# Six stacked masked graph attention layers with residuals and layer normalisation

A Trainium2 kernel in raw Bass, and a series of changes to it. Each change is traced through the code, then its result is given.

The kernel runs 64 groups of two graphs through six attention layers, as one software pipeline over the slots in `SLOTS`. In each slot every engine takes a fixed piece of several groups: `item(i)` picks a layer from 1 to 5 and a group, and `due(i, lead)` picks the group whose layer 0 has reached a given stage. The tensor engine projects, scores and transposes in PSUM banks, ScalarE moves banks out and takes exponentials, VectorE does row minima, reciprocals and statistics, and Pool normalises layer 0 probabilities and applies gamma and beta. Most buffers are small rings, and layer 0 softmax works in four units per group, with one PSUM bank per unit. All order between queues comes from counting semaphores, many of whose expected values are computed by `after`, `after_unit` and `NORM_AT`.

## The inputs

The reference program's inputs, by name, type and shape:

~~~text
x: float32 [128, 128, 256]
adj: int32 [128, 128, 128]
L0_gnn_Wq: float32 [256, 256]
L0_gnn_bq: float32 [256]
L0_gnn_Wk: float32 [256, 256]
L0_gnn_bk: float32 [256]
L0_gnn_Wv: float32 [256, 256]
L0_gnn_bv: float32 [256]
L0_gnn_Wo: float32 [256, 256]
L0_gnn_bo: float32 [256]
L0_gnn_gamma: float32 [256]
L0_gnn_beta: float32 [256]
L1_gnn_Wq: float32 [256, 256]
L1_gnn_Wk: float32 [256, 256]
L1_gnn_Wv: float32 [256, 256]
L1_gnn_Wo: float32 [256, 256]
L1_gnn_bo: float32 [256]
L1_gnn_gamma: float32 [256]
L1_gnn_beta: float32 [256]
L2_gnn_Wq: float32 [2, 128, 256]
L2_gnn_bq: float32 [2, 128]
L2_gnn_Wk: float32 [2, 128, 256]
L2_gnn_bk: float32 [2, 128]
L2_gnn_Wc: float32 [2, 256, 256]
L2_gnn_ln_g: float32 [2, 256]
L2_gnn_ln_b: float32 [2, 256]
L3_gnn_Wq: float32 [2, 128, 256]
L3_gnn_bq: float32 [2, 128]
L3_gnn_Wk: float32 [2, 128, 256]
L3_gnn_bk: float32 [2, 128]
L3_gnn_Wc: float32 [2, 256, 256]
L3_gnn_ln_g: float32 [2, 256]
L3_gnn_ln_b: float32 [2, 256]
~~~

## The kernel

This version passes the check below.

~~~python
from contextlib import ExitStack
import concourse.bass as bass
from concourse import mybir
F32 = mybir.dt.float32
F32R = mybir.dt.float32r
BF16 = mybir.dt.bfloat16
I32 = mybir.dt.int32
ALU = mybir.AluOpType
ACT = mybir.ActivationFunctionType
GRAPHS, N, D = 128, 128, 256
P = 128
KD = D // P
G = 2
S = 4
PASSES = GRAPHS // (G * S)
HEADS = 8
HD = D // HEADS
QUAD = P // HD
QUADS = HEADS // QUAD
LAYERS = 6
EPS = 1e-5
MASKED = 2.0**100
SCALE = [-(HD**-0.5), -(D**-0.5)] + [-(P**-0.5)] * 4
LARGEST = 3.0e38
CHUNKS = [
    [("wq0", D), ("wk0", D), ("wv0", D), ("wo0", D)],
    [("wqT1", D), ("wkT1", D), ("wvT1", D), ("wo1", D)],
    [(f"{m}{layer}", width) for layer in (2, 3) for m, width in (("wqT", P), ("wkT", P), ("wcT", D))],
    [(f"{m}{layer}", width) for layer in (4, 5) for m, width in (("wqT", P), ("wkT", P), ("wcT", D))],
]
CHUNK = KD * sum(width for _, width in CHUNKS[0])
SPLIT = {}
for _name, _width in CHUNKS[0][:3] + [("scores1", D), ("values1", D)] + CHUNKS[2] + CHUNKS[3]:
    SPLIT[_name] = (sum(KD * w for _, w in SPLIT.values()), _width)
SPLIT_COLUMNS = sum(KD * width for _, width in SPLIT.values())
ROWS = ["bv0", "bo0", "bo1"] + [f"{m}{layer}" for layer in range(LAYERS) for m in ("gamma", "beta")]
COLUMN_WIDTHS = {"bq0": KD, "bk0": KD}
COLUMN_WIDTHS |= {f"{m}{layer}": 1 for layer in range(2, LAYERS) for m in ("bq", "bk")}
COLUMNS = {name: sum(list(COLUMN_WIDTHS.values())[:n]) for n, name in enumerate(COLUMN_WIDTHS)}
COLUMN_COUNT = sum(COLUMN_WIDTHS.values())
GROUPS = PASSES * S
PERIOD = LAYERS - 1
STEP = PERIOD - 1
L0_LEAD = 12
FIRST = -L0_LEAD
LAST = PERIOD * (GROUPS - 1) + STEP * (LAYERS - 2) + 3
SLOTS = range(FIRST, LAST + 1)
def item(i):
    layer = 1 if i % PERIOD == 0 else LAYERS - i % PERIOD
    group = (i - STEP * (layer - 1)) // PERIOD
    return (layer, group) if 0 <= group < GROUPS else None
def due(i, lead):
    group, rest = divmod(i + lead, PERIOD)
    return group if rest == 0 and 0 <= group < GROUPS else None
ITEMS = [i for i in SLOTS if item(i)]
NTH = {i: n for n, i in enumerate(ITEMS)}
def after(i):
    return NTH[i] + 1
NORMS = [n for i in SLOTS for n in ([("item", i - 2)] if item(i - 2) else []) +
         ([("group", due(i, 2))] if due(i, 2) is not None else [])]
NORM_AT = {n: at for at, n in enumerate(NORMS)}
def layer_and_group(norm):
    kind, which = norm
    return (0, which) if kind == "group" else item(which)
def late_values(i):
    return i % PERIOD == STEP
def source_of(i):
    layer, group = item(i)
    return ("group", group) if layer == 1 else ("item", i - STEP)
KEPT = [i for i in ITEMS if item(i)[0] > 1]
KEPT_AT = {i: at for at, i in enumerate(KEPT)}
def after_unit(group, j):
    return group * QUAD + j + 1
def gnn_stack(nc: bass.Bass, x_in, xT_in, adj_in, w_in, rows_in, cols_in, eye_in, out):
    ctx = ExitStack()
    def sb(name, shape, dtype=F32):
        return ctx.enter_context(nc.sbuf_tensor(name, [P] + shape, dtype))
    def sem(name):
        return ctx.enter_context(nc.semaphore(name))
    def bank(name):
        return ctx.enter_context(nc.psum_tensor(name, [P, 512], F32))
    with ctx:
        w_hi = sb("w_hi", [SPLIT_COLUMNS], F32R)
        w_lo = sb("w_lo", [SPLIT_COLUMNS], F32R)
        wo0 = sb("wo0", [KD, D])
        rows = sb("rows", [len(ROWS), D])
        cols = sb("cols", [COLUMN_COUNT])
        eye = sb("eye", [P])
        eye16 = sb("eye16", [P], BF16)
        late_weights = sb("late_weights", [CHUNK])
        LOADS = 2
        x0 = sb("x0", [LOADS, G, D])
        x0T = sb("x0T", [LOADS, KD, G, N])
        adj = sb("adj", [LOADS, G, N], I32)
        x0T_hi = sb("x0T_hi", [LOADS, KD, G, N], F32R)
        x0T_lo = sb("x0T_lo", [LOADS, KD, G, N], F32R)
        q0T = sb("q0T", [KD, G, N])
        k0T = sb("k0T", [KD, G, N])
        v0 = sb("v0", [LOADS, G, D])
        probs0 = sb("probs0", [QUAD, G, QUADS, N])
        probs0T = sb("probs0T", [QUAD, G, QUADS, N])
        headsT = sb("headsT", [QUADS, G, N])
        negmax0 = sb("negmax0", [QUAD, G, QUADS])
        total0 = sb("total0", [QUAD, G, QUADS])
        rtotal0 = sb("rtotal0", [QUAD, G, QUADS])
        HELD = 6
        mask = sb("mask", [HELD, G, N], BF16)
        valid = sb("valid", [HELD, G])
        rvalid = sb("rvalid", [HELD, G])
        x = sb("x", [HELD, G, D])
        RING = 2
        xT_hi = sb("xT_hi", [RING, KD, G, N], F32R)
        xT_lo = sb("xT_lo", [RING, KD, G, N], F32R)
        xT = sb("xT", [KD, G, N])
        qT = sb("qT", [KD, G, N])
        kT = sb("kT", [G, N])
        v = sb("v", [RING, G, D])
        probs = sb("probs", [RING, G, N])
        probsT = sb("probsT", [RING, G, N])
        SMALL = 4
        negmax = sb("negmax", [SMALL, G])
        total = sb("total", [SMALL, G])
        rtotal = sb("rtotal", [SMALL, G])
        YS = 4
        y = sb("y", [YS, G, D])
        bn = sb("bn", [YS, G, 6])
        mv = sb("mv", [YS, G, 2])
        var_eps = sb("var_eps", [YS, G])
        rstd = sb("rstd", [YS, G])
        minus_half = sb("minus_half", [G])
        STORES = 2
        x_out = sb("x_out", [STORES, G, D])
        score_bank = bank("score_bank")
        context_bank = bank("context_bank")
        qk_bank = bank("qk_bank")
        value_bank = bank("value_bank")
        unit_bank = [bank(f"unit_bank{j}") for j in range(QUAD)]
        v0_bank, q0_bank, k0_bank, join_bank = unit_bank
        heads_bank = v0_bank
        first_loaded = sem("first_loaded")
        rest_loaded = sem("rest_loaded")
        later_loaded = [sem(f"chunk{chunk}_loaded") for chunk in (2, 3)]
        x0T_loaded = [sem(f"x0T_loaded{ring}") for ring in range(LOADS)]
        x0_loaded = [sem(f"x0_loaded{ring}") for ring in range(LOADS)]
        adj_loaded = [sem(f"adj_loaded{ring}") for ring in range(LOADS)]
        stored = [sem(f"stored{ring}") for ring in range(STORES)]
        consts_ready = sem("consts_ready")
        w0_hi_ready = sem("w0_hi_ready")
        w0_lo_ready = sem("w0_lo_ready")
        wo0_ready = sem("wo0_ready")
        eye16_ready = sem("eye16_ready")
        fused_in_psum = sem("fused_in_psum")
        w1_hi_ready = sem("w1_hi_ready")
        w1_lo_ready = sem("w1_lo_ready")
        later_hi_ready = sem("later_hi_ready")
        later_lo_ready = sem("later_lo_ready")
        x0T_hi_ready = sem("x0T_hi_ready")
        x0T_lo_ready = sem("x0T_lo_ready")
        q0_in_psum = sem("q0_in_psum")
        q0_ready = sem("q0_ready")
        k0_in_psum = sem("k0_in_psum")
        k0_ready = sem("k0_ready")
        v0_in_psum = sem("v0_in_psum")
        v0_ready = sem("v0_ready")
        scores0_in_psum = sem("scores0_in_psum")
        negmax0_ready = sem("negmax0_ready")
        exp0_ready = sem("exp0_ready")
        rtotal0_ready = sem("rtotal0_ready")
        probs0_ready = sem("probs0_ready")
        probs0T_in_psum = sem("probs0T_in_psum")
        probs0T_ready = sem("probs0T_ready")
        headsT_in_psum = sem("headsT_in_psum")
        headsT_ready = sem("headsT_ready")
        join_in_psum = sem("join_in_psum")
        residual0_ready = sem("residual0_ready")
        mask_ready = sem("mask_ready")
        valid_ready = sem("valid_ready")
        xT_in_psum = sem("xT_in_psum")
        xT_hi_ready = sem("xT_hi_ready")
        xT_ready = sem("xT_ready")
        xT_lo_ready = sem("xT_lo_ready")
        qk_in_psum = sem("qk_in_psum")
        qk_ready = sem("qk_ready")
        v_in_psum = sem("v_in_psum")
        v_ready = sem("v_ready")
        scores_in_psum = sem("scores_in_psum")
        negmax_ready = sem("negmax_ready")
        exp_ready = sem("exp_ready")
        rtotal_ready = sem("rtotal_ready")
        kept_ready = sem("kept_ready")
        probsT_in_psum = sem("probsT_in_psum")
        probsT_ready = sem("probsT_ready")
        context_in_psum = sem("context_in_psum")
        y_ready = sem("y_ready")
        stats_ready = sem("stats_ready")
        minus_half_ready = sem("minus_half_ready")
        var_eps_ready = sem("var_eps_ready")
        rstd_ready = sem("rstd_ready")
        z_ready = sem("z_ready")
        zg_ready = sem("zg_ready")
        x_ready = sem("x_ready")
        dve_step = sem("dve_step")
        def split(which, name, kd, lo=0, hi=None):
            at, width = SPLIT[name]
            return which[:, at + kd * width + lo:at + kd * width + (width if hi is None else hi)]
        def row_of_each(name):
            return rows[:, ROWS.index(name):ROWS.index(name) + 1, :].to_broadcast([P, G, D])
        def col(name, ft=0):
            return cols[:, COLUMNS[name] + ft:COLUMNS[name] + ft + 1]
        def by_graph(psum, width):
            return psum[:, 0:G * width].rearrange("p (g n) -> p g n", g=G)
        def flat(t):
            return t.rearrange("p g n -> p (g n)")
        def flat3(t):
            return t.rearrange("p k g n -> p (k g n)")
        def flat_unit(t):
            return t.rearrange("p g q n -> p (g q n)")
        def staged(chunk):
            if chunk == 0:
                return probs0T.ap().rearrange("p j g q n -> p (j g q n)")
            if chunk == 1:
                return probs0.ap().rearrange("p j g q n -> p (j g q n)")
            if chunk == 2:
                return x[:, HELD - 4:].rearrange("p s g d -> p (s g d)")
            return late_weights[:, :]
        def raw(name, kd, lo=0, hi=None):
            for chunk, members in enumerate(CHUNKS):
                at = 0
                for member, width in members:
                    if member == name:
                        return staged(chunk)[:, at + kd * width + lo:at + kd * width + (hi or width)]
                    at += KD * width
        first_columns = KD * 3 * D
        fused_at = [SPLIT["scores1"][0], SPLIT["values1"][0]]
        fused_bank = [score_bank, context_bank]
        later_at = [SPLIT["wqT2"][0], SPLIT["wqT4"][0]]
        def ring(i):
            return NTH[i] % RING
        def small(i):
            return NTH[i] % SMALL
        def held(i):
            return item(i)[1] % HELD
        block = ctx.enter_context(nc.Block())
        @block.sync
        def _(sp):
            def load_chunk(chunk, semaphore):
                sp.dma_start(staged(chunk), w_in[:, chunk * CHUNK:(chunk + 1) * CHUNK]).then_inc(semaphore, 16)
            def load_x0T(group):
                r = group % LOADS
                sp.dma_start(x0T[:, r], xT_in[group // S][:, group % S]).then_inc(x0T_loaded[r], 16)
            def load_x0(group):
                r = group % LOADS
                sp.dma_start(x0[:, r], x_in[group // S][:, group % S]).then_inc(x0_loaded[r], 16)
            def load_adj(group):
                r = group % LOADS
                sp.dma_start(adj[:, r], adj_in[group // S][:, group % S]).then_inc(adj_loaded[r], 16)
            def store(group):
                sp.wait_ge(x_ready, NORM_AT["item", PERIOD * group + STEP * (LAYERS - 2)] + 1)
                sp.dma_start(out[group // S][:, group % S], x_out[:, group % STORES]).then_inc(stored[group % STORES], 16)
            sp.dma_start(cols[:, :], cols_in).then_inc(first_loaded, 16)
            load_chunk(0, first_loaded)
            load_x0T(0)
            load_chunk(1, rest_loaded)
            sp.dma_start(rows[:, :, :], rows_in.partition_broadcast(P)).then_inc(rest_loaded, 16)
            sp.dma_start(eye[:, :], eye_in).then_inc(rest_loaded, 16)
            load_adj(0)
            load_x0T(1)
            load_chunk(2, later_loaded[0])
            load_x0(0)
            load_chunk(3, later_loaded[1])
            load_adj(1)
            load_x0(1)
            for i in SLOTS:
                if (group := due(i, 12)) is not None and group + LOADS < GROUPS:
                    sp.wait_ge(x0T_lo_ready, group + 1)
                    load_x0T(group + LOADS)
                if (group := due(i, 8)) is not None and group + LOADS < GROUPS:
                    sp.wait_ge(mask_ready, group + 1)
                    load_adj(group + LOADS)
                if (group := due(i, 2)) is not None and group + LOADS < GROUPS:
                    sp.wait_ge(y_ready, G * (NORM_AT["group", group] + 1))
                    load_x0(group + LOADS)
                if item(i - 2) and item(i - 2)[0] == LAYERS - 1:
                    store(item(i - 2)[1])
            for ring_stored in stored:
                sp.wait_ge(ring_stored, 16 * GROUPS // STORES)
        @block.tensor
        def _(pe):
            def project(psum, hi, lo, parts):
                for n, (name, at) in enumerate(parts):
                    halves = ((w_lo, hi), (w_hi, hi), (w_hi, lo))
                    for kd in range(KD):
                        for w, xT_half in halves:
                            mm = pe.matmul(psum[:, n * G * N:(n + 1) * G * N], split(w, name, kd, at, at + P),
                                           flat(xT_half[:, kd]), start=kd == 0 and w is w_lo,
                                           stop=kd == KD - 1 and xT_half is lo)
                return mm
            def values(psum, hi, lo, name, g):
                for kd in range(KD):
                    for w, xT_half in ((w_lo, hi), (w_hi, hi), (w_hi, lo)):
                        mm = pe.matmul(psum[:, g * D:(g + 1) * D], xT_half[:, kd, g], split(w, name, kd),
                                       start=kd == 0 and w is w_lo, stop=kd == KD - 1 and xT_half is lo)
                return mm
            def project_v0(group):
                r = group % LOADS
                pe.wait_ge(x0T_lo_ready, group + 1)
                if group > 0:
                    pe.wait_ge(probs0T_ready, after_unit(group - 1, 0))
                for g in range(G):
                    mm = values(v0_bank, x0T_hi[:, r], x0T_lo[:, r], "wv0", g)
                mm.then_inc(v0_in_psum, 1)
            def project_q0(group):
                r = group % LOADS
                if group > 0:
                    pe.wait_ge(probs0T_ready, after_unit(group - 1, 1))
                project(q0_bank, x0T_hi[:, r], x0T_lo[:, r], [("wq0", 0), ("wq0", P)]).then_inc(q0_in_psum, 1)
            def project_k0(group):
                r = group % LOADS
                if group > 0:
                    pe.wait_ge(probs0T_ready, after_unit(group - 1, 2))
                project(k0_bank, x0T_hi[:, r], x0T_lo[:, r], [("wk0", 0), ("wk0", P)]).then_inc(k0_in_psum, 1)
            def score0(group):
                pe.wait_ge(v0_ready, group + 1)
                pe.wait_ge(q0_ready, group + 1)
                pe.wait_ge(k0_ready, group + 1)
                if group > 0:
                    pe.wait_ge(headsT_ready, group)
                    pe.wait_ge(y_ready, G * (NORM_AT["group", group - 1] + 1))
                pe.wait_ge(mask_ready, group + 1)
                for j in range(QUAD):
                    pe.matmul(unit_bank[j][:, :], eye16[:, :],
                              mask[:, group % HELD].unsqueeze(2).to_broadcast([P, G, QUADS, N]),
                              start=True, stop=False)
                for g in range(G):
                    for quad in range(QUADS):
                        for j in range(QUAD):
                            r = j * HD
                            mm = pe.matmul(unit_bank[j][:, (g * QUADS + quad) * N:(g * QUADS + quad + 1) * N],
                                           q0T[r:r + HD, quad, g], k0T[r:r + HD, quad, g], start=False,
                                           stop=g == G - 1 and quad == QUADS - 1,
                                           tile_position=(r, 0))
                mm.then_inc(scores0_in_psum, 1)
            def transpose_probs0(group, j):
                pe.wait_ge(probs0_ready, after_unit(group, j))
                for g in range(G):
                    for quad in range(QUADS):
                        t = pe.transpose(unit_bank[j][:, (g * QUADS + quad) * N:(g * QUADS + quad + 1) * N],
                                         probs0[:, j, g, quad], eye[:, :])
                t.then_inc(probs0T_in_psum, 1)
            def heads0(group):
                pe.wait_ge(probs0T_ready, after_unit(group, QUAD - 1))
                pe.wait_ge(v0_ready, min(group + 2, GROUPS))
                for g in range(G):
                    for quad in range(QUADS):
                        for j in range(QUAD):
                            r, head = j * HD, quad * QUAD + j
                            mm = pe.matmul(heads_bank[r:r + HD, (quad * G + g) * N:(quad * G + g + 1) * N],
                                           v0[:, group % LOADS, g, head * HD:(head + 1) * HD], probs0T[:, j, g, quad],
                                           start=True, stop=True, tile_position=(0, r))
                mm.then_inc(headsT_in_psum, 1)
            def join_heads(group):
                pe.wait_ge(headsT_ready, group + 1)
                for g in range(G):
                    for kd in range(KD):
                        mm = pe.matmul(join_bank[:, g * D:(g + 1) * D], headsT[:, kd, g], wo0[:, kd],
                                       start=kd == 0, stop=kd == KD - 1)
                mm.then_inc(join_in_psum, 1)
            def fuse_layer1():
                pe.wait_ge(rest_loaded, 48)
                for psum, left, right in zip(fused_bank, ("wqT1", "wvT1"), ("wkT1", "wo1")):
                    for ft in range(KD):
                        for kd in range(KD):
                            mm = pe.matmul(psum[:, ft * D:(ft + 1) * D], raw(left, kd, ft * P, ft * P + P),
                                           raw(right, kd), start=kd == 0, stop=kd == KD - 1)
                    mm.then_inc(fused_in_psum, 1)
            def transpose_x(i):
                layer, group = item(i)
                pe.wait_ge(x_ready, NORM_AT[source_of(i)] + 1)
                if NTH[i] > 0:
                    pe.wait_ge(qk_ready, NTH[i])
                for kd in range(KD):
                    for g in range(G):
                        t = pe.transpose(qk_bank[:, (kd * G + g) * N:(kd * G + g + 1) * N],
                                         x[:, group % HELD, g, kd * P:(kd + 1) * P], eye[:, :])
                t.then_inc(xT_in_psum, 1)
            def project_qk(i):
                layer, group = item(i)
                parts = [("scores1", 0), ("scores1", P)] if layer == 1 else [(f"wqT{layer}", 0), (f"wkT{layer}", 0)]
                pe.wait_ge(xT_lo_ready, after(i))
                project(qk_bank, xT_hi[:, ring(i)], xT_lo[:, ring(i)], parts).then_inc(qk_in_psum, 1)
            def project_v(i, g):
                layer, group = item(i)
                if g == 0 and NTH[i] > 0:
                    pe.wait_ge(v_ready, NTH[i])
                mm = values(value_bank, xT_hi[:, ring(i)], xT_lo[:, ring(i)],
                            "values1" if layer == 1 else f"wcT{layer}", g)
                if g == G - 1:
                    mm.then_inc(v_in_psum, 1)
            def score(i):
                layer, group = item(i)
                pe.wait_ge(qk_ready, after(i))
                if NTH[i] > 0:
                    pe.wait_ge(probsT_ready, NTH[i])
                pe.matmul(score_bank[:, 0:G * N], eye16[:, :], flat(mask[:, group % HELD]), start=True, stop=False)
                for g in range(G):
                    if layer == 1:
                        for kd in range(KD):
                            mm = pe.matmul(score_bank[:, g * N:(g + 1) * N], qT[:, kd, g], xT[:, kd, g],
                                           start=False, stop=g == G - 1 and kd == KD - 1)
                    else:
                        mm = pe.matmul(score_bank[:, g * N:(g + 1) * N], qT[:, 0, g], kT[:, g],
                                       start=False, stop=g == G - 1)
                mm.then_inc(scores_in_psum, 1)
            def transpose_probs(i):
                pe.wait_ge(exp_ready, after(i))
                for g in range(G):
                    t = pe.transpose(score_bank[:, g * N:(g + 1) * N], probs[:, ring(i), g], eye[:, :])
                t.then_inc(probsT_in_psum, 1)
            def context(i):
                pe.wait_ge(probsT_ready, after(i))
                pe.wait_ge(v_ready, after(i))
                if NTH[i] > 0:
                    pe.wait_ge(y_ready, G * (NORM_AT["item", ITEMS[NTH[i] - 1]] + 1))
                for g in range(G):
                    mm = pe.matmul(context_bank[:, g * D:(g + 1) * D], probsT[:, ring(i), g], v[:, ring(i), g],
                                   start=True, stop=True)
                mm.then_inc(context_in_psum, 1)
            pe.wait_ge(w0_lo_ready, 1)
            pe.wait_ge(eye16_ready, 1)
            for i in SLOTS:
                if i == 0:
                    pe.wait_ge(w1_lo_ready, 2)
                if i in (STEP, 3 * STEP):
                    pe.wait_ge(later_lo_ready, 1 if i == STEP else 2)
                if item(i - 1):
                    score(i - 1)
                if item(i - 1) and late_values(i - 1):
                    project_v(i - 1, 1)
                if (group := due(i, 6)) is not None:
                    score0(group)
                if (group := due(i, 4)) is not None:
                    transpose_probs0(group, 1)
                if (group := due(i, 8)) is not None:
                    project_q0(group)
                if (group := due(i, 7)) is not None:
                    project_k0(group)
                if item(i - 2):
                    context(i - 2)
                if item(i):
                    project_qk(i)
                if (group := due(i, 9)) is not None:
                    project_v0(group)
                if (group := due(i, 3)) is not None:
                    transpose_probs0(group, 3)
                if (group := due(i, 2)) is not None:
                    join_heads(group)
                if item(i - 1):
                    transpose_probs(i - 1)
                if item(i):
                    project_v(i, 0)
                if item(i) and not late_values(i):
                    project_v(i, 1)
                if (group := due(i, 5)) is not None:
                    transpose_probs0(group, 0)
                if (group := due(i, 4)) is not None:
                    transpose_probs0(group, 2)
                if (group := due(i, 3)) is not None:
                    heads0(group)
                if item(i + 1):
                    transpose_x(i + 1)
                if i == -7:
                    fuse_layer1()
        @block.scalar
        def _(act):
            act.preload_act_table_set("natural_log_exp_and_others")
            def split_x0T(group):
                r = group % LOADS
                act.wait_ge(x0T_loaded[r], 16 * (group // LOADS + 1))
                act.copy(flat3(x0T_hi[:, r]), flat3(x0T[:, r])).then_inc(x0T_hi_ready, 1)
            def move_q0(group):
                act.wait_ge(q0_in_psum, group + 1)
                for ft in range(KD):
                    m = act.activation(flat(q0T[:, ft]), q0_bank[:, ft * G * N:(ft + 1) * G * N], ACT.Identity,
                                       bias=col("bq0", ft), scale=SCALE[0])
                m.then_inc(q0_ready, 1)
            def move_k0(group):
                act.wait_ge(k0_in_psum, group + 1)
                for ft in range(KD):
                    m = act.activation(flat(k0T[:, ft]), k0_bank[:, ft * G * N:(ft + 1) * G * N], ACT.Identity,
                                       bias=col("bk0", ft))
                m.then_inc(k0_ready, 1)
            def exp0(group, j):
                act.wait_ge(negmax0_ready, after_unit(group, j))
                for g in range(G):
                    for quad in range(QUADS):
                        at = (g * QUADS + quad) * N
                        e = act.activation(probs0[:, j, g, quad], unit_bank[j][:, at:at + N], ACT.Exp, scale=-1.0,
                                           bias=negmax0[:, j, g, quad:quad + 1],
                                           accum_out=total0[:, j, g, quad:quad + 1])
                e.then_inc(exp0_ready, 1)
            def move_probs0T(group, j):
                act.wait_ge(probs0T_in_psum, after_unit(group, j))
                act.copy(flat_unit(probs0T[:, j]), unit_bank[j][:, :]).then_inc(probs0T_ready, 1)
            def move_headsT(group):
                act.wait_ge(headsT_in_psum, group + 1)
                act.copy(flat3(headsT[:, :]), heads_bank[:, :]).then_inc(headsT_ready, 1)
            def split_hi(i):
                layer, group = item(i)
                act.wait_ge(xT_in_psum, after(i))
                if NTH[i] >= RING:
                    act.wait_ge(v_in_psum, after(i) - RING)
                act.copy(flat3(xT_hi[:, ring(i)]), qk_bank[:, :]).then_inc(xT_hi_ready, 1)
                if layer == 1:
                    act.copy(flat3(xT[:, :]), qk_bank[:, :]).then_inc(xT_ready, 1)
            def move_qk(i):
                layer, group = item(i)
                act.wait_ge(qk_in_psum, after(i))
                if layer == 1:
                    m = act.activation(flat3(qT[:, :]), qk_bank[:, :], ACT.Copy, scale=SCALE[1])
                else:
                    act.activation(flat(qT[:, 0]), qk_bank[:, 0:G * N], ACT.Identity, bias=col(f"bq{layer}"),
                                   scale=SCALE[layer])
                    m = act.activation(flat(kT[:, :]), qk_bank[:, G * N:2 * G * N], ACT.Identity,
                                       bias=col(f"bk{layer}"))
                m.then_inc(qk_ready, 1)
            def move_v(i):
                act.wait_ge(v_in_psum, after(i))
                act.copy(flat(v[:, ring(i)]), value_bank[:, :]).then_inc(v_ready, 1)
            def softmax(i):
                act.wait_ge(negmax_ready, after(i))
                for g in range(G):
                    e = act.activation(probs[:, ring(i), g], score_bank[:, g * N:(g + 1) * N], ACT.Exp, scale=-1.0,
                                       bias=negmax[:, small(i), g:g + 1], accum_out=total[:, small(i), g:g + 1])
                e.then_inc(exp_ready, 1)
            def move_probsT(i):
                act.wait_ge(probsT_in_psum, after(i))
                act.copy(flat(probsT[:, ring(i)]), score_bank[:, 0:G * N]).then_inc(probsT_ready, 1)
            act.wait_ge(first_loaded, 32)
            act.copy(w_hi[:, 0:first_columns], staged(0)[:, 0:first_columns]).then_inc(w0_hi_ready, 1)
            for kd in range(KD):
                m = act.copy(wo0[:, kd], raw("wo0", kd))
            m.then_inc(wo0_ready, 1)
            def split_fused(n):
                act.wait_ge(fused_in_psum, n + 1)
                act.copy(w_hi[:, fused_at[n]:fused_at[n] + KD * D], fused_bank[n][:, :]).then_inc(w1_hi_ready, 1)
            def split_later(n):
                act.wait_ge(later_loaded[n], 16)
                act.copy(w_hi[:, later_at[n]:later_at[n] + CHUNK], staged(2 + n)).then_inc(later_hi_ready, 1)
            act.wait_ge(consts_ready, 1)
            for i in SLOTS:
                if item(i):
                    split_hi(i)
                if item(i - 1) and item(i - 1)[0] != 1 and not late_values(i - 1):
                    move_v(i - 1)
                if (group := due(i, 4)) is not None:
                    move_probs0T(group, 0)
                if (group := due(i, 3)) is not None:
                    move_probs0T(group, 2)
                if (group := due(i, 2)) is not None:
                    move_headsT(group)
                if (group := due(i, 12)) is not None:
                    split_x0T(group)
                if item(i - 1):
                    softmax(i - 1)
                if (group := due(i, 6)) is not None:
                    exp0(group, 0)
                if (group := due(i, 5)) is not None:
                    exp0(group, 1)
                if (group := due(i, 4)) is not None:
                    move_probs0T(group, 1)
                    exp0(group, 3)
                if (group := due(i, 8)) is not None:
                    move_q0(group)
                if (group := due(i, 7)) is not None:
                    move_k0(group)
                if item(i - 1) and late_values(i - 1):
                    move_v(i - 1)
                if item(i):
                    move_qk(i)
                if item(i - 1):
                    move_probsT(i - 1)
                if (group := due(i, 5)) is not None:
                    exp0(group, 2)
                if (group := due(i, 3)) is not None:
                    move_probs0T(group, 3)
                if i == -7:
                    split_fused(0)
                    split_fused(1)
                if i in (-5, -4):
                    split_later(i + 5)
        @block.vector
        def _(dve):
            steps = [0]
            def note(instruction):
                steps[0] += 1
                instruction.then_inc(dve_step, 1)
                return steps[0]
            def split_weight(at, columns, source):
                return dve.tensor_tensor(w_lo[:, at:at + columns], source, w_hi[:, at:at + columns].bitcast(F32),
                                         ALU.subtract)
            def move_v0(group):
                dve.wait_ge(v0_in_psum, group + 1)
                dve.tensor_tensor(v0[:, group % LOADS], by_graph(v0_bank, D), row_of_each("bv0"),
                                  ALU.add).then_inc(v0_ready, 1)
            def make_mask(group):
                r = group % LOADS
                dve.wait_ge(adj_loaded[r], 16 * (group // LOADS + 1))
                dve.tensor_scalar(mask[:, group % HELD], adj[:, r], 0.0, MASKED, ALU.is_equal,
                                  ALU.mult).then_inc(mask_ready, 1)
            def row_max0(group, j):
                dve.wait_ge(scores0_in_psum, group + 1)
                dve.tensor_reduce(negmax0[:, j].rearrange("p g q -> p (g q)"),
                                  unit_bank[j][:, :].rearrange("p (t n) -> p t n", n=N),
                                  mybir.AxisListType.X, ALU.min).then_inc(negmax0_ready, 1)
            def find_valid(group):
                h = group % HELD
                dve.wait_ge(negmax0_ready, after_unit(group, 0))
                done = note(dve.tensor_scalar(valid[:, h], negmax0[:, 0, :, 0], 0.5 * MASKED, None, ALU.is_lt))
                dve.wait_ge(dve_step, done)
                dve.reciprocal(rvalid[:, h], valid[:, h]).then_inc(valid_ready, 1)
            def reciprocal0(group, j):
                dve.wait_ge(exp0_ready, after_unit(group, j))
                dve.reciprocal(rtotal0[:, j], total0[:, j]).then_inc(rtotal0_ready, 1)
            def reciprocal_total(i):
                dve.wait_ge(exp_ready, after(i))
                dve.reciprocal(rtotal[:, small(i)], total[:, small(i)]).then_inc(rtotal_ready, 1)
            def split_lo(i):
                layer, group = item(i)
                if layer == 1:
                    dve.wait_ge(xT_ready, group + 1)
                else:
                    dve.wait_ge(xT_hi_ready, after(i))
                dve.tensor_tensor(flat3(xT_lo[:, ring(i)]), qk_bank[:, :], flat3(xT_hi[:, ring(i)]).bitcast(F32),
                                  ALU.subtract).then_inc(xT_lo_ready, 1)
            def row_max(i):
                dve.wait_ge(scores_in_psum, after(i))
                dve.tensor_reduce(negmax[:, small(i)], by_graph(score_bank, N), mybir.AxisListType.X,
                                  ALU.min).then_inc(negmax_ready, 1)
            def move_v1(i):
                dve.wait_ge(v_in_psum, after(i))
                dve.tensor_tensor(v[:, ring(i)], by_graph(value_bank, D), row_of_each("bo1"),
                                  ALU.add).then_inc(v_ready, 1)
            def add_residual(norm):
                layer, group = layer_and_group(norm)
                at = NORM_AT[norm]
                r = at % YS
                if layer == 0:
                    dve.wait_ge(join_in_psum, group + 1)
                    dve.wait_ge(residual0_ready, group + 1)
                    dve.wait_ge(valid_ready, group + 1)
                    psum, factor, kept = join_bank, rvalid[:, group % HELD], x0[:, group % LOADS]
                else:
                    dve.wait_ge(context_in_psum, after(norm[1]))
                    if layer == 1:
                        dve.wait_ge(rtotal_ready, after(norm[1]))
                    else:
                        dve.wait_ge(kept_ready, KEPT_AT[norm[1]] + 1)
                    psum, factor, kept = context_bank, rtotal[:, small(norm[1])], x[:, group % HELD]
                if at >= YS:
                    dve.wait_ge(zg_ready, at - YS + 1)
                for g in range(G):
                    dve.scalar_tensor_tensor(y[:, r, g], psum[:, g * D:(g + 1) * D], factor[:, g:g + 1],
                                             kept[:, g], ALU.mult, ALU.add).then_inc(y_ready, 1)
            def statistics(norm):
                at = NORM_AT[norm]
                r = at % YS
                for g in range(G):
                    dve.wait_ge(y_ready, at * G + g + 1)
                    last = note(dve.bn_stats(bn[:, r, g], y[:, r, g]))
                for g in range(G):
                    dve.wait_ge(dve_step, last - (G - 1) + g)
                    m = dve.bn_aggr(mv[:, r, g], bn[:, r, g])
                m.then_inc(stats_ready, 1)
            def normalise(norm):
                at = NORM_AT[norm]
                r = at % YS
                dve.wait_ge(rstd_ready, at + 1)
                for g in range(G):
                    m = dve.tensor_scalar(y[:, r, g], y[:, r, g], mv[:, r, g, 0:1], rstd[:, r, g:g + 1],
                                          ALU.subtract, ALU.mult)
                m.then_inc(z_ready, 1)
            dve.wait_ge(first_loaded, 32)
            for layer in range(2, LAYERS):
                dve.tensor_scalar(col(f"bq{layer}"), col(f"bq{layer}"), SCALE[layer], None, ALU.mult)
            for ft in range(KD):
                m = dve.tensor_scalar(col("bq0", ft), col("bq0", ft), SCALE[0], None, ALU.mult)
                if ft == KD - 1:
                    m.then_inc(consts_ready, 1)
            dve.wait_ge(w0_hi_ready, 1)
            split_weight(0, first_columns, staged(0)[:, 0:first_columns]).then_inc(w0_lo_ready, 1)
            dve.wait_ge(rest_loaded, 48)
            dve.tensor_copy(eye16[:, :], eye[:, :]).then_inc(eye16_ready, 1)
            dve.wait_ge(wo0_ready, 1)
            for i in SLOTS:
                if item(i - 1):
                    row_max(i - 1)
                if item(i):
                    split_lo(i)
                if (group := due(i, 6)) is not None:
                    row_max0(group, 0)
                if (group := due(i, 5)) is not None:
                    reciprocal0(group, 0)
                    row_max0(group, 2)
                if (group := due(i, 4)) is not None:
                    reciprocal0(group, 2)
                if item(i - 1) and item(i - 1)[0] == 1:
                    move_v1(i - 1)
                if item(i - 2):
                    add_residual(("item", i - 2))
                    statistics(("item", i - 2))
                if item(i - 1):
                    reciprocal_total(i - 1)
                if (group := due(i, 6)) is not None:
                    row_max0(group, 1)
                if (group := due(i, 5)) is not None:
                    reciprocal0(group, 1)
                    row_max0(group, 3)
                if (group := due(i, 9)) is not None:
                    move_v0(group)
                if (group := due(i, 4)) is not None:
                    find_valid(group)
                    reciprocal0(group, 3)
                if (group := due(i, 8)) is not None:
                    make_mask(group)
                if item(i - 2):
                    normalise(("item", i - 2))
                if (group := due(i, 2)) is not None:
                    add_residual(("group", group))
                    statistics(("group", group))
                    normalise(("group", group))
                if i == -7:
                    for n in range(2):
                        dve.wait_ge(w1_hi_ready, n + 1)
                        split_weight(fused_at[n], KD * D, fused_bank[n][:, :]).then_inc(w1_lo_ready, 1)
        @block.gpsimd
        def _(pool):
            def split_x0T(group):
                r = group % LOADS
                pool.wait_ge(x0T_hi_ready, group + 1)
                pool.tensor_tensor(flat3(x0T_lo[:, r]), flat3(x0T[:, r]), flat3(x0T_hi[:, r]).bitcast(F32),
                                   ALU.subtract).then_inc(x0T_lo_ready, 1)
            def make_residual0(group):
                r = group % LOADS
                pool.wait_ge(x0_loaded[r], 16 * (group // LOADS + 1))
                pool.tensor_tensor(x0[:, r], x0[:, r], row_of_each("bo0"), ALU.add).then_inc(residual0_ready, 1)
            def keep_valid(i):
                if item(i)[0] > 1:
                    pool.wait_ge(rtotal_ready, after(i))
                    pool.tensor_tensor(rtotal[:, small(i)], rtotal[:, small(i)], valid[:, held(i)],
                                       ALU.mult).then_inc(kept_ready, 1)
            def find_rstd(norm):
                at = NORM_AT[norm]
                r = at % YS
                pool.wait_ge(stats_ready, at + 1)
                pool.tensor_scalar(var_eps[:, r], mv[:, r, :, 1], EPS, None, ALU.add).then_inc(var_eps_ready, 1)
                pool.wait_ge(var_eps_ready, at + 1)
                pool.tensor_tensor(rstd[:, r], var_eps[:, r], minus_half[:, :], ALU.pow).then_inc(rstd_ready, 1)
            def normalise_probs0(group, j):
                pool.wait_ge(rtotal0_ready, after_unit(group, j))
                for g in range(G):
                    m = pool.tensor_tensor(probs0[:, j, g], probs0[:, j, g],
                                           rtotal0[:, j, g].unsqueeze(2).to_broadcast([P, QUADS, N]), ALU.mult)
                m.then_inc(probs0_ready, 1)
            def result(norm):
                layer, group = layer_and_group(norm)
                return x_out[:, group % STORES] if layer == LAYERS - 1 else x[:, group % HELD]
            def scale(norm):
                layer, group = layer_and_group(norm)
                if layer == LAYERS - 1 and group >= STORES:
                    pool.wait_ge(stored[group % STORES], 16 * (group // STORES))
                pool.wait_ge(z_ready, NORM_AT[norm] + 1)
                pool.tensor_tensor(result(norm), y[:, NORM_AT[norm] % YS], row_of_each(f"gamma{layer}"),
                                   ALU.mult).then_inc(zg_ready, 1)
            def shift(norm):
                layer, group = layer_and_group(norm)
                pool.wait_ge(zg_ready, NORM_AT[norm] + 1)
                pool.tensor_tensor(result(norm), result(norm), row_of_each(f"beta{layer}"),
                                   ALU.add).then_inc(x_ready, 1)
            def split_later(n):
                pool.wait_ge(later_hi_ready, n + 1)
                at = later_at[n]
                pool.tensor_tensor(w_lo[:, at:at + CHUNK], staged(2 + n), w_hi[:, at:at + CHUNK].bitcast(F32),
                                   ALU.subtract).then_inc(later_lo_ready, 1)
            pool.memset(minus_half[:, :], -0.5).then_inc(minus_half_ready, 1)
            pool.wait_ge(minus_half_ready, 1)
            for i in SLOTS:
                if (group := due(i, 5)) is not None:
                    normalise_probs0(group, 0)
                if (group := due(i, 4)) is not None:
                    normalise_probs0(group, 2)
                if (group := due(i, 3)) is not None:
                    normalise_probs0(group, 3)
                    make_residual0(group)
                if (group := due(i, 12)) is not None:
                    split_x0T(group)
                if item(i - 2):
                    find_rstd(("item", i - 2))
                if (group := due(i, 5)) is not None:
                    normalise_probs0(group, 1)
                if item(i - 1):
                    keep_valid(i - 1)
                if item(i - 2):
                    scale(("item", i - 2))
                if (group := due(i, 2)) is not None:
                    find_rstd(("group", group))
                if item(i - 2):
                    shift(("item", i - 2))
                if (group := due(i, 2)) is not None:
                    scale(("group", group))
                    shift(("group", group))
                if i == FIRST:
                    pool.wait_ge(rest_loaded, 48)
                if i in (-4, -3):
                    split_later(i + 4)
def kernel(**inputs):
    import numpy as np
    import concourse.bacc as bacc
    from concourse.bass_utils import run_bass_kernel_spmd
    a = {name: np.asarray(value) for name, value in inputs.items()}
    x = a["x"].reshape(PASSES, S, G, N, D)
    rows_of = {"bv0": a["L0_gnn_bv"], "bo0": a["L0_gnn_bo"], "bo1": a["L1_gnn_bo"]}
    parity = np.arange(P) // HD % 2
    cols_of = {"bq0": a["L0_gnn_bq"], "bk0": a["L0_gnn_bk"],
               "head_scale": np.concatenate([SCALE[0] * (parity == n) for n in range(2)]).astype(np.float32)}
    weights_of = {f"w{m}0": a[f"L0_gnn_W{m}"] for m in "qkvo"}
    weights_of |= {f"w{m}T1": a[f"L1_gnn_W{m}"].T for m in "qkv"} | {"wo1": a["L1_gnn_Wo"]}
    for layer in range(2):
        rows_of[f"gamma{layer}"], rows_of[f"beta{layer}"] = a[f"L{layer}_gnn_gamma"], a[f"L{layer}_gnn_beta"]
    for layer in range(2, LAYERS):
        name, k = f"L{2 + (layer - 2) // 2}_gnn_", (layer - 2) % 2
        rows_of[f"gamma{layer}"], rows_of[f"beta{layer}"] = a[name + "ln_g"][k], a[name + "ln_b"][k]
        cols_of[f"bq{layer}"], cols_of[f"bk{layer}"] = a[name + "bq"][k], a[name + "bk"][k]
        for m in "qkc":
            weights_of[f"w{m}T{layer}"] = a[name + f"W{m}"][k].T
    cols_of |= {f"{m}{layer}": rows_of[f"{m}{layer}"] for layer in range(LAYERS - 1) for m in ("gamma", "beta")}
    arrays = {
        "x_in": x.transpose(0, 3, 1, 2, 4),
        "xT_in": x.reshape(PASSES, S, G, N, KD, P).transpose(0, 5, 1, 4, 2, 3),
        "adj_in": a["adj"].reshape(PASSES, S, G, N, N).transpose(0, 3, 1, 2, 4),
        "w_in": np.concatenate([weights_of[n].reshape(KD, P, width).transpose(1, 0, 2).reshape(P, KD * width)
                                for chunk in CHUNKS for n, width in chunk], axis=1),
        "rows_in": np.stack([rows_of[n] for n in ROWS]),
        "cols_in": np.concatenate([cols_of[n].reshape(-1, P).T for n in COLUMNS], axis=1),
        "eye_in": np.eye(P, dtype=np.float32),
    }
    arrays = {name: np.ascontiguousarray(value) for name, value in arrays.items()}
    nc = bacc.Bacc("TRN2", target_bir_lowering=False, num_devices=1)
    args = [nc.dram_tensor(name, value.shape, mybir.dt.from_np(value.dtype), kind="ExternalInput").ap()
            for name, value in arrays.items()]
    out = nc.dram_tensor("out", (PASSES, N, S, G, D), F32, kind="ExternalOutput").ap()
    gnn_stack(nc, *args, out)
    r = run_bass_kernel_spmd(nc, [arrays], core_ids=[0])
    return r.results[0]["out"].transpose(0, 2, 3, 1, 4).reshape(GRAPHS, N, D)
~~~

## The check

Each version is built for the chip and then run in the instruction-level simulator with its race detector on. The run must end, and the outputs must be finite and agree with the reference within bounds. A version can fail by a data race (a PSUM bank conflict among them), a semaphore race, a deadlock, NaN or inf, wrong values, a read of memory that it has not written, or a refusal by the build. The simulator fills memory that was never written with NaN and refuses most reads of bytes that still belong to an earlier tile.

## Change 1, to the kernel above

~~~diff
--- before.py
+++ after.py
@@ -761,21 +761,19 @@
                     m = pool.tensor_tensor(probs0[:, j, g], probs0[:, j, g],
                                            rtotal0[:, j, g].unsqueeze(2).to_broadcast([P, QUADS, N]), ALU.mult)
                 m.then_inc(probs0_ready, 1)
-            def result(norm):
+            def scale_and_shift(norm):
                 layer, group = layer_and_group(norm)
-                return x_out[:, group % STORES] if layer == LAYERS - 1 else x[:, group % HELD]
-            def scale(norm):
-                layer, group = layer_and_group(norm)
-                if layer == LAYERS - 1 and group >= STORES:
-                    pool.wait_ge(stored[group % STORES], 16 * (group // STORES))
+                r = NORM_AT[norm] % YS
+                if layer == LAYERS - 1:
+                    new = x_out[:, group % STORES]
+                    if group >= STORES:
+                        pool.wait_ge(stored[group % STORES], 16 * (group // STORES))
+                else:
+                    new = x[:, group % HELD]
                 pool.wait_ge(z_ready, NORM_AT[norm] + 1)
-                pool.tensor_tensor(result(norm), y[:, NORM_AT[norm] % YS], row_of_each(f"gamma{layer}"),
-                                   ALU.mult).then_inc(zg_ready, 1)
-            def shift(norm):
-                layer, group = layer_and_group(norm)
+                pool.tensor_tensor(new, y[:, r], row_of_each(f"gamma{layer}"), ALU.mult).then_inc(zg_ready, 1)
                 pool.wait_ge(zg_ready, NORM_AT[norm] + 1)
-                pool.tensor_tensor(result(norm), result(norm), row_of_each(f"beta{layer}"),
-                                   ALU.add).then_inc(x_ready, 1)
+                pool.tensor_tensor(new, new, row_of_each(f"beta{layer}"), ALU.add).then_inc(x_ready, 1)
             def split_later(n):
                 pool.wait_ge(later_hi_ready, n + 1)
                 at = later_at[n]
@@ -786,6 +784,7 @@
             for i in SLOTS:
                 if (group := due(i, 5)) is not None:
                     normalise_probs0(group, 0)
+                    normalise_probs0(group, 1)
                 if (group := due(i, 4)) is not None:
                     normalise_probs0(group, 2)
                 if (group := due(i, 3)) is not None:
@@ -795,19 +794,13 @@
                     split_x0T(group)
                 if item(i - 2):
                     find_rstd(("item", i - 2))
-                if (group := due(i, 5)) is not None:
-                    normalise_probs0(group, 1)
                 if item(i - 1):
                     keep_valid(i - 1)
                 if item(i - 2):
-                    scale(("item", i - 2))
+                    scale_and_shift(("item", i - 2))
                 if (group := due(i, 2)) is not None:
                     find_rstd(("group", group))
-                if item(i - 2):
-                    shift(("item", i - 2))
-                if (group := due(i, 2)) is not None:
-                    scale(("group", group))
-                    shift(("group", group))
+                    scale_and_shift(("group", group))
                 if i == FIRST:
                     pool.wait_ge(rest_loaded, 48)
                 if i in (-4, -3):
~~~

The change merges `scale` and `shift` into `scale_and_shift`, places the group's `find_rstd` after the item's shift, and moves `normalise_probs0(group, 1)` directly behind unit 0. Two things are to be checked: whether `rtotal0_ready` for unit 1 can arrive without the `find_rstd` that now follows its wait, and whether `zg_ready` and `x_ready` still rise in `NORM_AT` order.

In the `due(i, 5)` slot `i` is a multiple of 5, so `item(i - 2)` is of layer 3. Ahead of `reciprocal0(group, 1)` the vector queue runs that item's `add_residual` and `statistics`. The residual takes `kept_ready` from slot i - 1 and `zg_ready` of the norm four places back, scaled in slot i - 3 or before. The statistics wait on the vector engine's own `y_ready` and `dve_step`. `exp0(group, 1)` stands behind `split_hi(i)` and `softmax(i - 1)`, which use `x` shifted in slot i - 2 or before. No step needs `find_rstd` of slot i, so Pool's wait is met.

`NORMS` lists the item norm of a slot, then the group norm. The two calls of `scale_and_shift` run in that order, and each raises `zg_ready` and `x_ready` once. The item's `z_ready` comes from `normalise`, which precedes the group's `add_residual`, so it needs no group `rstd`. `pool.wait_ge(zg_ready, NORM_AT[norm] + 1)` still parts the write of `new` from the add that reads it. Each count names its own norm.

Verdict: it passes the check.

Result: the version passed the check.

## Change 2, to the kernel above

~~~diff
--- before.py
+++ after.py
@@ -562,6 +562,8 @@
                     split_x0T(group)
                 if item(i - 1):
                     softmax(i - 1)
+                if item(i - 1) and late_values(i - 1):
+                    move_v(i - 1)
                 if (group := due(i, 6)) is not None:
                     exp0(group, 0)
                 if (group := due(i, 5)) is not None:
~~~

On the scalar queue, the change adds a `move_v(i - 1)` for late-values items directly after `softmax(i - 1)`, and the later call before `move_qk(i)` stays. Two things are to be checked: whether `v_in_psum` can reach its count without scalar work that stands behind the added wait, and whether `v_ready` rises once per item, as the waits in `context` and `project_v` assume.

`move_v(i - 1)` waits for `v_in_psum` at `after(i - 1)`. For a late item, `project_v(i - 1, 1)` raises it directly behind `score(i - 1)` on the tensor queue, with no wait of its own when `g` is 1. `softmax(i - 1)`, ahead of the added copy, already needs that score, so no scalar work behind the wait is missing.

The first late item is 4, with `NTH[4]` equal to 1 and `ring(4)` equal to 1. Both copies stand in slot 5, parted by `exp0(2, 1)`. Each writes `v[:, 1]` and waits for `v_in_psum` at 2, met before the first copy. `exp0(2, 1)` waits for `negmax0_ready` from `row_max0(2, 1)`, a vector step of slot 4. Neither wait depends on the first copy's `v_ready`, so the second write of `v` is unordered against the first, a data race.

`v_ready` also stands at 3 after item 4, where `after(4)` is 2. `context(5)` takes that 3 for `move_v1(5)`, but it stands in slot 7, so the copies of slot 5 are met first.

Verdict: it fails with a data race.

Result: the version failed with a data race.

~~~text
RaceCondition: Single-core race (core 0)
WRITE(v) without proper synchronization with prior op WRITE(v) which is Activation instruction #83, but this WRITE is only synchronized with Activation instructions through #78.
Prior Instruction I-22208 : ACT TensorCopy wait:S[v_in_psum]>=2 out=[dt.float32@v_set+512:[[1024, 128], [1, 512]]] in=[dt.float32@value_bank_set:[[512, 128], [1, 512]]]  update:S[v_ready]++1
Current Instruction I-22215 : ACT TensorCopy wait:S[v_in_psum]>=2 out=[dt.float32@v_set+512:[[1024, 128], [1, 512]]] in=[dt.float32@value_bank_set:[[512, 128], [1, 512]]]  update:S[v_ready]++1
~~~

## Change 3, on top of change 1

~~~diff
--- before.py
+++ after.py
@@ -562,10 +562,12 @@
                     split_x0T(group)
                 if item(i - 1):
                     softmax(i - 1)
+                if item(i - 1) and late_values(i - 1):
+                    move_v(i - 1)
                 if (group := due(i, 6)) is not None:
                     exp0(group, 0)
                 if (group := due(i, 5)) is not None:
-                    exp0(group, 1)
+                    exp0(group, 2)
                 if (group := due(i, 4)) is not None:
                     move_probs0T(group, 1)
                     exp0(group, 3)
@@ -573,14 +575,12 @@
                     move_q0(group)
                 if (group := due(i, 7)) is not None:
                     move_k0(group)
-                if item(i - 1) and late_values(i - 1):
-                    move_v(i - 1)
                 if item(i):
                     move_qk(i)
                 if item(i - 1):
                     move_probsT(i - 1)
-                if (group := due(i, 5)) is not None:
-                    exp0(group, 2)
+                if (group := due(i, 6)) is not None:
+                    exp0(group, 1)
                 if (group := due(i, 3)) is not None:
                     move_probs0T(group, 3)
                 if i == -7:
@@ -701,6 +701,7 @@
                 if (group := due(i, 5)) is not None:
                     reciprocal0(group, 0)
                     row_max0(group, 2)
+                    reciprocal0(group, 1)
                 if (group := due(i, 4)) is not None:
                     reciprocal0(group, 2)
                 if item(i - 1) and item(i - 1)[0] == 1:
@@ -713,7 +714,6 @@
                 if (group := due(i, 6)) is not None:
                     row_max0(group, 1)
                 if (group := due(i, 5)) is not None:
-                    reciprocal0(group, 1)
                     row_max0(group, 3)
                 if (group := due(i, 9)) is not None:
                     move_v0(group)
~~~

The change moves the late `move_v` behind `softmax`, `exp0(group, 1)` to the end of the `due(i, 6)` slot, `exp0(group, 2)` into its old place, and `reciprocal0(group, 1)` ahead of the residual work. Two things are to be checked: whether `exp0_ready` and `rtotal0_ready` still rise in unit order, and whether `row_max0(group, 1)` can run without scalar work behind the moved `exp0(group, 1)`.

Group g has its `due(i, 6)` slot at 5g - 6. The scalar queue runs `exp0(group, 0)` and, at its end, `exp0(group, 1)` there, `exp0(group, 2)` in slot 5g - 5 and `exp0(group, 3)` in slot 5g - 4. `exp0_ready` so passes 4g + 1 to 4g + 4 in unit order. `reciprocal0` runs units 0 and 1 in slot 5g - 5 and units 2 and 3 in slot 5g - 4, each once, so `rtotal0_ready` does the same.

`row_max0(group, 1)` stands in slot 5g - 6 behind `add_residual`, `statistics` and `reciprocal_total(i - 1)`. The residual needs `context(i - 2)`, whose `probsT_ready` and `v_ready` come from slot i - 1. The total needs `exp_ready` from `softmax(i - 1)`, ahead in the same slot. The scores are those of `scores0_in_psum` at g + 1, which `row_max0(group, 0)` has already taken. `negmax0_ready` so reaches 4g + 2 without scalar work behind `exp0(group, 1)`.

`exp0(group, 2)` needs `row_max0(group, 2)`, which stands behind `reciprocal0(group, 0)` and ahead of unit 1's reciprocal. The moved `move_v` needs `project_v(i - 1, 1)`, directly behind `score(i - 1)`.

Verdict: it passes the check.

Result: the version passed the check.
